# Causal attention plus top-2 expert feed-forward over one shared layernorm

A Trainium2 kernel in raw Bass, and a series of changes to it. Each change is traced through the code, then its result is given.

`layernorm_and_router` normalises 64 token tiles in units of four through four-deep rings `x4` and `xn4`, stores them to `xn_dram` and forms router logits. `route` picks two experts per token, `experts` runs the feed-forward over expert slots, and `attention_and_sum` walks 64 units of one batch and one head pair, adding the gathered expert rows into `ot[q]` and storing one output tile per unit after the first eight. Each phase is one or two blocks in which the engines run their own instruction streams, with most iterations in hardware `Fori` loops. Order between engines comes mostly from `Count` objects, whose `wait` asks for `n * self.per + (self.start + k)` on one semaphore. Because `n` may be a loop value, the same expression serves every iteration, and a threshold of zero passes at once.

## The inputs

The reference program's inputs, by name, type and shape:

~~~text
L0_attn_x: float32 [8, 1024, 256]
L0_attn_w_qkv: float32 [256, 16, 192]
L0_attn_w_out: float32 [16, 64, 256]
L0_ffn_wg: float32 [256, 8]
L0_ffn_w1: float32 [8, 256, 1024]
L0_ffn_b1: float32 [8, 1024]
L0_ffn_w2: float32 [8, 1024, 256]
L0_ffn_b2: float32 [8, 256]
~~~

## The kernel

This version passes the check below. Parts that the changes do not touch are left out, as marked.

~~~python
from contextlib import ExitStack
import numpy as np
import concourse.bass as bass
from concourse import mybir
F32, F32R, BF16 = mybir.dt.float32, mybir.dt.float32r, mybir.dt.bfloat16
U32 = mybir.dt.uint32
ALU, ACT, AX = mybir.AluOpType, mybir.ActivationFunctionType, mybir.AxisListType
P = 128
BATCH, SEQ, MODEL = 8, 1024, 256
TOKENS = BATCH * SEQ
TILES = TOKENS // P
MC = MODEL // P
HEADS, HDIM = 16, 64
PAIRS = HEADS // 2
QT = SEQ // P
EXPERTS, TOPK, HIDDEN = 8, 2, 1024
CAP = TOPK * TOKENS // EXPERTS
SLOTS = EXPERTS * CAP
HC = HIDDEN // P
EPS = 1e-5
QSCALE = HDIM ** -0.5
MASKED = -0.7 * 3.3895314e38
# ... lines 23 to 25 left out
    def wait(self, eng, n, k):
        eng.wait_ge(self.sem, n * self.per + (self.start + k))
def apart(eng, sem):
    eng.sem_inc(sem, 1)
def constants(nc, ctx):
    t = {}
    for name, dt in (("ident", F32), ("identb", BF16), ("mask", BF16), ("upper", BF16), ("ones", BF16)):
        t[name] = ctx.enter_context(nc.sbuf_tensor(name, [P, P], dt))
    with ExitStack() as tmp:
        s_set, s_done = (tmp.enter_context(nc.semaphore(n)) for n in ("s_const_set", "s_const"))
        block = tmp.enter_context(nc.Block())
        @block.gpsimd
        def _(g):
            g.memset(t["ident"][:], 0.0)
            g.memset(t["identb"][:], 0.0)
            g.memset(t["mask"][:], 0.0)
            g.memset(t["ones"][:], 1.0)
            g.memset(t["upper"][:], 1.0).then_inc(s_set, 1)
            g.wait_ge(s_set, 1)
            for name in ("ident", "identb"):
                g.affine_select(t[name][:], t[name][:], [[-1, P]], ALU.not_equal, 1.0, base=0, channel_multiplier=1)
            g.affine_select(t["mask"][:], t["mask"][:], [[-1, P]], ALU.is_ge, MASKED, base=0, channel_multiplier=1)
            g.affine_select(t["upper"][:], t["upper"][:], [[1, P]], ALU.is_gt, 0.0, base=0,
                            channel_multiplier=-1).then_inc(s_done, 1)
            g.wait_ge(s_done, 1)
    return t
def layernorm_and_router(nc, k, x, wg, xn_dram, logits):
    UT, RING = 4, 4
    UNITS = TILES // UT
    ROUNDS = UNITS // RING
    CU = RING // 2
    CT = CU * UT
    COLS = P // UT
    xv = x.rearrange("b s m -> (b s) m").rearrange("(u t p) m -> u p t m", t=UT, p=P)
    xnv = xn_dram.rearrange("(u t p) m -> u p t m", t=UT, p=P)
    with ExitStack() as c:
        sb = lambda n, s, d=F32: c.enter_context(nc.sbuf_tensor(n, s, d))
        ps = lambda n, s: c.enter_context(nc.psum_tensor(n, s, F32))
        sem = lambda n: c.enter_context(nc.semaphore(n))
        two = lambda f: [f(i) for i in range(2)]
        x4 = [sb(f"x4_{i}", [P, UT, MODEL]) for i in range(RING)]
        xn4 = [sb(f"xn4_{i}", [P, UT, MODEL]) for i in range(RING)]
        xT = two(lambda i: sb(f"xT_{i}", [P, UT * MC, P]))
        stats = two(lambda i: sb(f"stats_{i}", [P, CT, 6]))
        mv = two(lambda i: sb(f"mv_{i}", [P, CT, 2]))
        root = two(lambda i: sb(f"root_{i}", [P, CT]))
        guess, sq = sb("guess", [P, CT]), sb("sq", [P, CT])
        rstd = two(lambda i: sb(f"rstd_{i}", [P, CT]))
        wg_sb = sb("wg_sb", [P, MC, COLS])
        lT = two(lambda i: sb(f"lT_{i}", [P, P]))
        eps = sb("eps", [P, 1])
        pT = two(lambda i: ps(f"pT_{i}", [P, 2, 512]))
        pL = two(lambda i: ps(f"pL_{i}", [P, P]))
        pG = two(lambda i: ps(f"pG_{i}", [P, UT, COLS]))
        s_wg, s_wz, s_eps, s_apart = sem("s_wg"), sem("s_wz"), sem("s_eps"), sem("s_apart_ln")
        in_ = [Count(sem(f"s_in{i}"), 16) for i in range(RING)]
        out_ = [Count(sem(f"s_out{i}"), 16) for i in range(RING)]
        stat = Count(sem("s_stat"), 1)
        norm = Count(sem("s_norm"), 1)
        normp = Count(sem("s_normp"), 1)
        tr = Count(sem("s_tr"), 1, RING)
        trc = Count(sem("s_trc"), 1)
        lg = Count(sem("s_lg"), 1)
        lgc = Count(sem("s_lgc"), 1)
        gt = Count(sem("s_gt"), 1)
        gtc = Count(sem("s_gtc"), 1)
        aggr = Count(sem("s_aggr"), 1)
        rooted = Count(sem("s_root"), 1)
        refine = Count(sem("s_refine"), 5)
        block = c.enter_context(nc.Block())
        DVE_TILES, POOL_TILES = range(UT - 1), range(UT - 1, UT)
        def normalise(e, q, tiles, done):
            h, at = q // CU, q % CU * UT
            for t in tiles:
                ins = e.tensor_scalar(xn4[q][:, t, :], x4[q][:, t, :], mv[h][:, at + t, 0:1],
                                      rstd[h][:, at + t:at + t + 1], ALU.subtract, ALU.mult)
            ins.then_inc(done.sem, 1)
        def rounds(eng, body, end):
            body(0, True, False)
            with eng.Fori(1, ROUNDS - 1 if end else ROUNDS) as i:
                body(i, False, False)
            if end:
                body(ROUNDS - 1, False, True)
        @block.sync
        def _(e):
            e.dma_start(x4[0][:], xv[0]).then_inc(in_[0].sem, 16)
            e.wait_ge(s_wz, 1)
            e.dma_start(wg_sb[:, :, 0:EXPERTS], wg.rearrange("(c p) n -> p c n", p=P)).then_inc(s_wg, 16)
            for q in range(1, RING):
                e.dma_start(x4[q][:], xv[q]).then_inc(in_[q].sem, 16)
            def body(i, first, last):
                for q in range(RING):
                    u = i * RING + q
                    norm.wait(e, u, 1)
                    apart(e, s_apart)
                    normp.wait(e, u, 1)
                    apart(e, s_apart)
                    if not last:
                        e.dma_start(x4[q][:], xv[bass.ds(u + RING, 1)].rearrange("u p t m -> (u p) t m")).then_inc(in_[q].sem, 16)
                    e.dma_start(xnv[bass.ds(u, 1)].rearrange("u p t m -> (u p) t m"), xn4[q][:]).then_inc(out_[q].sem, 16)
            rounds(e, body, True)
            for q in range(RING):
                out_[q].wait(e, ROUNDS - 1, 16)
        @block.vector
        def _(e):
            e.memset(eps[:], EPS).then_inc(s_eps, 1)
            e.memset(wg_sb[:], 0.0).then_inc(s_wz, 1)
            def aggregate(u, q):
                h, at = q // CU, q % CU * UT
                stat.wait(e, u, 1)
                apart(e, s_apart)
                for t in range(at, at + UT):
                    ins = e.bn_aggr(mv[h][:, t, :], stats[h][:, t, :])
                if q % CU == CU - 1:
                    ins.then_inc(aggr.sem, 1)
            def invert(n, h):
                def step(ins, j):
                    ins.then_inc(refine.sem, 1)
                    if j < 5:
                        refine.wait(e, n, j)
                rooted.wait(e, n, 1)
                step(e.reciprocal(guess[:], root[h][:]), 1)
                step(e.tensor_tensor(sq[:], guess[:], guess[:], ALU.mult), 2)
                step(e.scalar_tensor_tensor(sq[:], mv[h][:, :, 1], EPS, sq[:], ALU.add, ALU.mult), 3)
                step(e.tensor_scalar(sq[:], sq[:], -0.5, 1.5, ALU.mult, ALU.add), 4)
                step(e.tensor_tensor(rstd[h][:], guess[:], sq[:], ALU.mult), 5)
            def finish(n, h, first):
                invert(n, h)
                refine.wait(e, n, 5)
                for b in range(CU):
                    q = h * CU + b
                    if not first:
                        out_[q].wait(e, n // 2 - 1 if isinstance(n, int) else (n - h) // 2 - 1, 16)
                        tr.wait(e, n * CU + b - RING, 1)
                    normalise(e, q, DVE_TILES, norm)
            def body(i, first, last):
                for q in range(RING):
                    u = i * RING + q
                    in_[q].wait(e, i, 16)
                    h, at = q // CU, q % CU * UT
                    for t in range(UT):
                        ins = e.bn_stats(stats[h][:, at + t, :], x4[q][:, t, :])
                    ins.then_inc(stat.sem, 1)
                    if q % CU == 0 and not (first and q == 0):
                        finish(2 * i + h - 1, 1 - h, first or (h == 0 and isinstance(i, int) and i == 1))
                    if q % CU == 0 and not first:
                        normp.wait(e, u - RING + CU - 1, 1)
                    aggregate(u, q)
            rounds(e, body, False)
            finish(2 * ROUNDS - 1, 1, False)
        @block.gpsimd
        def _(e):
            def body(i, first, last):
                for q in range(RING):
                    u = i * RING + q
                    refine.wait(e, 2 * i + q // CU, 5)
                    apart(e, s_apart)
                    if not first:
                        out_[q].wait(e, i - 1, 16)
                        apart(e, s_apart)
                        tr.wait(e, u - RING, 1)
                        apart(e, s_apart)
                    normalise(e, q, POOL_TILES, normp)
            rounds(e, body, False)
        @block.scalar
        def _(e):
            e.wait_ge(s_eps, 1)
            def sqrt(n, h):
                aggr.wait(e, n, 1)
                e.activation(root[h][:], mv[h][:, :, 1], ACT.Sqrt, bias=eps[:, 0:1]).then_inc(rooted.sem, 1)
            def take(u, b):
                lg.wait(e, u, 1)
                e.activation(lT[b][:], pL[b][:], ACT.Copy).then_inc(lgc.sem, 1)
            def keep(u, b):
                gt.wait(e, u, 1)
                apart(e, s_apart)
                e.activation(logits[:, bass.ds(u * UT, UT), :], pG[b][:, :, 0:EXPERTS], ACT.Copy).then_inc(gtc.sem, 1)
            def body(i, first, last):
                for q in range(RING):
                    u, b = i * RING + q, q % 2
                    if q % CU == 0 and not (last and q >= CU):
                        sqrt(2 * i + q // CU + 1, 1 - q // CU)
                    if not (first and q == 0):
                        take(u - 1, 1 - b)
                    tr.wait(e, u, 1)
                    for h in range(2):
                        ins = e.activation(xT[b][:, 4 * h:4 * h + 4, :].rearrange("p a b -> p (a b)"), pT[b][:, h, :], ACT.Copy)
                    ins.then_inc(trc.sem, 1)
                    if not (first and q == 0):
                        keep(u - 1, 1 - b)
            sqrt(0, 0)
            rounds(e, body, True)
            take(UNITS - 1, 1)
            keep(UNITS - 1, 1)
        @block.tensor
        def _(e):
            e.sem_inc(tr.sem, RING)
            e.wait_ge(s_wg, 16)
            def transposes(u, q, first):
# ... lines 225 to 259 left out
def route(nc, k, logits, pick, slot_token):
    E = EXPERTS
    SLOT_TILES = SLOTS // P
    with ExitStack() as c:
        sb = lambda n, s, d=F32: c.enter_context(nc.sbuf_tensor(n, s, d))
        sem = lambda n: c.enter_context(nc.semaphore(n))
# ... lines 266 to 277 left out
        GT = 2
        GROUPS, MARKS = TILES // GT, GT * TOPK
# ... lines 280 to 285 left out
        pW, pN = (c.enter_context(nc.psum_tensor(n, [P, TOPK, E, TILES], F32)) for n in ("pW", "pN"))
        pS = c.enter_context(nc.psum_tensor("pS", [P, SLOT_TILES], F32))
# ... lines 288 to 297 left out
        def _(e):
            small = {"allow_small_or_imprecise_dtypes": True}
            e.iota(ramp[:], [[0, TILES], [-1, E]], base=E, channel_multiplier=0, **small).then_inc(s_iota, 1)
            e.iota(column[:], [[0, MARKS], [1, P]], base=0, channel_multiplier=0, **small)
            e.iota(token[:], [[P, TILES]], base=0, channel_multiplier=1, **small).then_inc(s_iota, 1)
# ... lines 303 to 370 left out
        def _(e):
            e.wait_ge(s_max, 1)
            e.activation(ex[:].rearrange("p a b -> p (a b)"), w[:].rearrange("p a b -> p (a b)"), ACT.Exp).then_inc(s_exp, 1)
            e.wait_ge(s_iota, 2)
            def puts(i, first):
                for b in range(2):
                    g = 2 * i + b
                    if not first:
                        added.wait(e, g - 2, 1)
                        apart(e, s_apart[1])
                    high_.wait(e, g, 1)
                    apart(e, s_apart[1])
                    for t in range(GT):
                        ms = slice(t * TOPK, (t + 1) * TOPK)
                        ins = e.activation(put[b][:, ms, :], at_high[b][:, ms, :], ACT.Copy,
                                           scale=token[:, bass.ds(g * GT + t, 1)])
                    ins.then_inc(put_.sem, 1)
            puts(0, True)
            with e.Fori(1, GROUPS // 2) as i:
                puts(i, False)
        @block.tensor
        def _(e):
            for j in range(TOPK):
                e.wait_ge(s_hot, j + 1)
                flat = lambda t: t[:, j].rearrange("p e t -> p (e t)")
                e.matmul(flat(pW), k["upper"][:], flat(hot), start=True, stop=True)
                ins = e.matmul(flat(pN), k["ones"][:], flat(hot), start=True, stop=True)
            ins.then_inc(s_cnt, 1)
            def add(i, first, last):
                for b in range(2):
                    g = 2 * i + b
                    low_.wait(e, g, 1)
                    put_.wait(e, g, 1)
                    for m in range(MARKS):
                        ins = e.matmul(pS[:], at_low[b][:, m, :], put[b][:, m, :], start=(first and b == 0 and m == 0),
                                       stop=(last and b == 1 and m == MARKS - 1))
                    ins.then_inc(added.sem, 1)
            add(0, True, False)
            with e.Fori(1, GROUPS // 2 - 1) as i:
                add(i, False, False)
            add(GROUPS // 2 - 1, False, True)
def experts(nc, k, xn_dram, slot_token, w1, b1, w2, b2, y_dram):
    GS = 512
    GROUPS = SLOTS // GS
    PER = CAP // GS
    GT = GS // P
    with ExitStack() as c:
        sb = lambda n, s, d=F32: c.enter_context(nc.sbuf_tensor(n, s, d))
        ps = lambda n, s: c.enter_context(nc.psum_tensor(n, s, F32))
        sem = lambda n: c.enter_context(nc.semaphore(n))
# ... lines 421 to 456 left out
        NE = EXPERTS // 2
# ... lines 458 to 467 left out
        def _(e):
            def load_w(x, q):
                e.dma_start(w1r[:], row(w1v, x).rearrange("e p c h -> (e p) c h")).then_inc(wload.sem, 16)
                e.dma_start(w2r[:], row(w2v, x).rearrange("e p c h -> (e p) c h")).then_inc(wload.sem, 16)
                e.dma_start(b2c[q][:], row(b2, x).to_broadcast([P, MODEL])).then_inc(wload.sem, 16)
            load_w(0, 0)
            e.dma_start(b1r[:], b1.rearrange("e (h p) -> (e h) p", p=P)).then_inc(s_b1, 16)
            def body(i, first, last):
                for par in range(2):
                    x = 2 * i + par
                    for g in range(PER):
                        sg, q = PER * x + g, g % 2
                        if g == 0 and not (last and par == 1):
                            wlo.wait(e, x, 2)
                            if not (first and par == 0):
                                apart(e, s_apart[1])
                                yv.wait(e, sg, 0)
                            apart(e, s_apart[1])
                            load_w(x + 1, 1 - par)
                        for t in range(GT):
                            if first and par == 0 and g == 0:
                                continue
                            yv.wait(e, sg - 1, t + 1)
                            apart(e, s_apart[1])
                            e.dma_start(row(yv_d, (sg - 1) * GT + t).rearrange("s p m -> (s p) m"), yb[t][:]).then_inc(yst[t].sem, 16)
            loop(e, body)
            for t in range(GT):
                yv.wait(e, GROUPS - 1, t + 1)
                e.dma_start(yv_d[(GROUPS - 1) * GT + t], yb[t][:]).then_inc(yst[t].sem, 16)
            for t in range(GT):
                yst[t].wait(e, GROUPS - 1, 16)
# ... lines 499 to 591 left out
        def _(e):
            def rows(sg, q, first=False):
                tX.wait(e, sg, 1)
                if not first:
                    fH.wait(e, sg - 2, HC)
                for m in range(MC):
                    ins = e.activation(xh[q][:, m, :], pX[m][:], ACT.Copy)
                ins.then_inc(xhi.sem, 1)
            e.wait_ge(s_b1t, 1)
            e.activation(b1T[:], pY[0][:, 0:EXPERTS * HC], ACT.Copy).then_inc(s_b1c0, 1)
            rows(0, 0, True)
            def body(i, first, last):
                for par in range(2):
                    x = 2 * i + par
                    e.wait_ge(s_b1c0, 1)
                    e.activation(b1c[par][:], b1T[:, bass.ds(x * HC, HC)], ACT.Copy).then_inc(bias.sem, 1)
                    bias.wait(e, x, 1)
                    for g in range(PER):
                        sg, q = PER * x + g, g % 2
                        start = first and par == 0 and g == 0
                        for hc in range(HC):
                            fH.wait(e, sg, hc + 1)
                            if not (start and hc < 2):
                                hlo.wait(e, sg, hc - 1)
                            e.activation(h32[hc % 2][:], pH[hc % 4][:], ACT.Relu, bias=b1c[par][:, hc:hc + 1]).then_inc(rl.sem, 1)
                            rl.wait(e, sg, hc + 1)
                            if hc == 0 and not (first and par == 0 and g < 2):
                                fY.wait(e, sg - 2, GT)
                            e.activation(hh[q][:, hc, :], h32[hc % 2][:], ACT.Copy).then_inc(hhi.sem, 1)
                            if hc == 2 and not (last and par == 1 and g == PER - 1):
                                rows(sg + 1, (g + 1) % 2, start)
            loop(e, body)
# ... lines 624 to 630 left out
            def split(x, q, j):
                raw, hi, lo = ((w1r, w1h[q], w1l[q]), (w2r, w2h[q], w2l[q]))[j]
                whi.wait(e, x, j + 1)
                e.tensor_tensor(lo[:], raw[:], hi[:].bitcast(F32), ALU.subtract).then_inc(wlo.sem, 1)
# ... lines 635 to 661 left out
def attention_and_sum(nc, k, x, xn_dram, w_qkv, w_out, pick, y_dram, out):
    UNITS = BATCH * PAIRS
    STEPS, LAG, RING = 2 * QT, 3, 4
    HALF = 512
    HT = HALF // P
    GQ = 2 * P
    GROUPS = SEQ // GQ
    AHEAD = QT + 1
    width = lambda s: (s // 2 + 1) * P
    shift = lambda s: P if width(s) == HALF + P else 0
    CH = [[b for b in (min(HT, s // 2 + 1), s // 2 + 1 - HT) if b > 0] for s in range(STEPS)]
    FIRST_CH = [sum(len(x) for x in CH[:s]) for s in range(STEPS + 1)]
    CHUNKS = FIRST_CH[STEPS]
    assert all(FIRST_CH[4 * g] % 2 == 0 for g in range(GROUPS + 1)) and STEPS % RING == 0
    STEP_OF = {"q0": 0, "q1": 1, "k0": 1, "k1": 2, "v0": 3, "xn": 4, "t0": 6, "v1": 7, "o0": 8, "t1": 9, "o1": 10,
               "o2": 11, "o3": 12}
    FULL = sorted(STEP_OF, key=STEP_OF.get)
    BEFORE = [p for p in FULL if p[0] in "qkvt"]
    FIRST = [p for p in FULL if p[0] != "o"]
    TAIL = [p for p in FULL if p[0] == "o"]
    SHORT = 2 * HT
    BANK_OF = {p: i % 3 if STEP_OF[p] < SHORT else 2 for i, p in enumerate(FULL)}
    assert all(STEP_OF[p] >= 1 for p in FULL if BANK_OF[p] == 1)
    BY_ACT = {"q0", "q1", "k0", "k1", "v0", "v1", "xn"}
    BY_DVE = {"q0", "q1", "k0", "k1", "t0", "t1", "xn", "o0", "o1", "o2", "o3"}
    def pieces(n):
        if isinstance(n, int):
            return BEFORE if n < 0 else FIRST if n == 0 else TAIL if n >= UNITS - 1 else FULL
        return FULL
    class Pieces:
# ... lines 692 to 694 left out
        def wait(self, eng, n, name=None):
            if isinstance(n, int):
                v = sum(self.of(pieces(m)) for m in range(-1, n))
            else:
                v = n * self.of(FULL) + (self.of(BEFORE) + self.of(FIRST) - self.of(FULL))
            if name is not None:
                names = pieces(n)
                v = v + self.of(names[:names.index(name) + 1])
            eng.wait_ge(self.sem, v)
    with ExitStack() as c:
        sb = lambda n, s, d=F32: c.enter_context(nc.sbuf_tensor(n, s, d))
        ps = lambda n, s: c.enter_context(nc.psum_tensor(n, s, F32))
        sem = lambda n: c.enter_context(nc.semaphore(n))
# ... lines 708 to 725 left out
        S = two(lambda i: ps(f"S{i}", [P, SEQ]))
        T = two(lambda i: ps(f"T{i}", [P, HALF]))
        O = ps("O", [P, GQ])
# ... lines 729 to 748 left out
        with ExitStack() as pre:
            psem = lambda n: pre.enter_context(nc.semaphore(n))
# ... lines 751 to 759 left out
            def _(e):
                for t in range(AHEAD):
                    if t >= 4:
                        e.wait_ge(s_tr, t - 3)
                    e.dma_start(ring[t % 4], xnv[t]).then_inc(s_xn[t % 4], 16)
                    if t == 1:
                        e.dma_start(wr[:].rearrange("p c h d -> p c (h d)"), wv[0]).then_inc(s_w0, 16)
                        e.dma_start(wo_raw, wov).then_inc(s_wo, 16)
                        e.dma_start(res[:, 0:QT, :], x[0].rearrange("(t p) m -> p t m", p=P)).then_inc(s_res0, 16)
                e.wait_ge(s_res0, 16)
            @block.tensor
            def _(e):
                for t in range(AHEAD):
                    e.wait_ge(s_xn[t % 4], 16 * (t // 4 + 1))
                    if t >= 4:
                        e.wait_ge(s_lo, t - 3)
                    for m in range(MC):
                        ins = e.transpose(bank[t % 4][:, m * P:(m + 1) * P], ring[t % 4][:, m * P:(m + 1) * P], k["ident"][:])
                    ins.then_inc(s_tr, 1)
            @block.scalar
            def _(e):
                for t in range(AHEAD):
                    e.wait_ge(s_tr, t + 1)
                    e.activation(flat(xnh[:, t]), bank[t % 4][:, 0:MODEL], ACT.Copy).then_inc(s_hi, 1)
            @block.vector
            def _(e):
                for t in range(AHEAD):
                    e.wait_ge(s_hi, t + 1)
                    e.tensor_tensor(flat(xnl[:, t]), bank[t % 4][:, 0:MODEL], flat(xnh[:, t]).bitcast(F32),
                                    ALU.subtract).then_inc(s_lo, 1)
                e.wait_ge(s_wohi, 1)
                e.tensor_tensor(wol[:], wo_raw, woh[:].bitcast(F32), ALU.subtract).then_inc(s_wolo, 1)
            @block.gpsimd
            def _(e):
                e.wait_ge(s_w0, 16)
                split_weights(e, s_w0hi, lambda: e.wait_ge(s_w0hi, 1), s_w0lo)
                e.wait_ge(s_wo, 16)
                e.tensor_scalar(woh[:], wo_raw, 1.0, 1.0, ALU.mult, ALU.mult).then_inc(s_wohi, 1)
        score = Count(sem("s_score"), STEPS)
        negmax = Count(sem("s_negmax"), STEPS)
        expd = Count(sem("s_expd"), STEPS)
        recip = Count(sem("s_recip"), STEPS)
        scaled = Count(sem("s_scaled"), STEPS)
        turned = Count(sem("s_turned"), CHUNKS)
        kept = two(lambda i: Count(sem(f"s_kept{i}"), CHUNKS // 2))
        pv = Count(sem("s_pv"), GROUPS)
        ohi, olo = Count(sem("s_ohi"), GROUPS), Count(sem("s_olo"), GROUPS)
        filled = Pieces(sem("s_filled"), set(FULL))
        act = Pieces(sem("s_act"), BY_ACT)
        dve = Pieces(sem("s_dve"), BY_DVE)
        dup = Count(sem("s_dup"), 64)
        wload = Count(sem("s_wload_a"), 16)
        whi, wlo = Count(sem("s_whi_a"), 1), Count(sem("s_wlo_a"), 1)
        xload = Count(sem("s_xload"), 16)
        rload = Count(sem("s_rload"), 16)
        picked = Count(sem("s_picked"), 1)
        ygot = Count(sem("s_ygot"), 32)
        sum1, sum2, summed = (Count(sem(f"s_sum{i}"), 1) for i in range(3))
        stored = two(lambda i: Count(sem(f"s_stored{i}"), 16))
        s_apart = {n: sem(f"s_apart_{n}") for n in ("sp", "pool", "act")}
        ytail = sem("s_ytail")
        block = c.enter_context(nc.Block())
        def units(eng, unit):
            def pair(j, early, first=False, last=False):
                for q in range(2):
                    unit(2 * j + q, q, j, early, first and q == 0, last and q == 1)
            pair(0, True, first=True)
            with eng.Fori(1, QT // 2) as j:
                pair(j, True)
            with eng.Fori(QT // 2, UNITS // 2 - 1) as j:
                pair(j, False)
            pair(UNITS // 2 - 1, False, last=True)
        def lagged(n, q, s):
            return (n, q, s - LAG) if s >= LAG else (n - 1, 1 - q, s - LAG + STEPS)
        def group_at(n, q, s):
            for d in range(2):
                for g in range(GROUPS):
                    part = s + d * STEPS - (4 * g + 3 + LAG + 1)
                    if 0 <= part <= g:
                        return (n - d, (q + d) % 2, g, part)
            return None
        real = lambda n: not (isinstance(n, int) and n < 0)
        exists = lambda n: not (isinstance(n, int) and not 0 <= n < UNITS)
        @block.sync
        def _(e):
            def load_w(n):
                e.dma_start(wr[:].rearrange("p c h d -> p c (h d)"),
                            row(wv, n % PAIRS).rearrange("g p c d -> (g p) c d")).then_inc(wload.sem, 16)
            def double(n, q):
                act.wait(e, n, "q1")
                apart(e, s_apart["sp"])
                dve.wait(e, n, "q1")
                apart(e, s_apart["sp"])
                for t in (qh, ql):
                    e.dma_start(t[q][0][HDIM:P, :].bitcast(F32), t[q][0][0:HDIM, :].bitcast(F32)).then_inc(dup.sem, 16)
                    e.dma_start(t[q][1][0:HDIM, :].bitcast(F32), t[q][1][HDIM:P, :].bitcast(F32)).then_inc(dup.sem, 16)
            load_w(1)
            double(-1, 0)
            wlo.wait(e, 0, 1)
            load_w(2)
            def unit(n, q, j, early, first, last):
                if not last:
                    if not first:
                        filled.wait(e, n - 1, "xn")
                        apart(e, s_apart["sp"])
                    e.dma_start(xnt[:], row(xnv, (n + AHEAD) % TILES).rearrange("t p m -> (t p) m")).then_inc(xload.sem, 16)
                    double(n, 1 - q)
                    if not (isinstance(n, int) and n > 1):
                        wlo.wait(e, n + 1, 1)
                        apart(e, s_apart["sp"])
                        load_w(n + 3)
                if not early:
                    summed.wait(e, n - QT, 1)
                    apart(e, s_apart["sp"])
                    e.dma_start(row(outv, n - QT).rearrange("t p m -> (t p) m"), ot[q][:]).then_inc(stored[q].sem, 16)
                if not (isinstance(n, int) and n > 1):
                    e.dma_start(flat(res[:, bass.ds((n + QT) % (2 * QT), 1), :]),
                                row(xv, (n + QT) % TILES).rearrange("t p m -> (t p) m")).then_inc(rload.sem, 16)
            units(e, unit)
            for t in range(QT):
                m = UNITS - QT + t
                summed.wait(e, m, 1)
                e.dma_start(outv[m], ot[m % 2][:]).then_inc(stored[m % 2].sem, 16)
            for q in range(2):
                stored[q].wait(e, TILES // 2 - 1, 16)
        @block.tensor
        def _(e):
            def project(n, name):
                W = work_bank(name)
                w, f = "qkv".index(name[0]), int(name[1])
                if name == "q0" and real(n):
                    wlo.wait(e, n, 1)
                i = 0
                t0 = ((n + 1) // PAIRS) % 2 * QT + f * HT
                for m in range(MC):
                    for ws, xs in ((wh, xnh), (wh, xnl), (wl, xnh)):
                        ins = e.matmul(W, ws[:, m, w].rearrange("p h d -> p (h d)"), xs[:, bass.ds(t0, HT), m, :],
                                       start=(i == 0), stop=(i == 3 * MC - 1))
                        i += 1
                return ins
            def turn_v(name):
                W = work_bank(name)
                for b in range(HT):
                    ins = e.transpose(W[:, b * P:(b + 1) * P], vT[:, b * P:(b + 1) * P], k["ident"][:])
                return ins
            def turn_xn(n):
                xload.wait(e, n, 16)
                W = work_bank("xn")
                for m in range(MC):
                    ins = e.transpose(W[:, m * P:(m + 1) * P], xnt[:, m * P:(m + 1) * P], k["ident"][:])
                return ins
            def out_project(n, q, j):
                W = work_bank(f"o{j}")
# ... lines 913 to 920 left out
            def work(n, q, name):
                before = pieces(n)[:pieces(n).index(name)]
                same = [x for x in before if BANK_OF[x] == BANK_OF[name]]
                prev = same[-1] if same else None
                if prev is not None or (BANK_OF[name] == 2 and real(n)) or (isinstance(n, int) and n == 0):
                    if prev is None or prev in BY_ACT:
                        act.wait(e, n, prev)
# ... lines 928 to 937 left out
                else:
                    ins = out_project(n - 1, 1 - q, int(name[1]))
                ins.then_inc(filled.sem, 1)
            def scores(n, q, s, first):
# ... lines 942 to 965 left out
            def turn_p(n, q, s):
                scaled.wait(e, n, s + 1)
                for i, blocks in enumerate(CH[s]):
                    ch = FIRST_CH[s] + i
                    if not (isinstance(n, int) and n == 0 and ch < 2):
                        kept[ch % 2].wait(e, n, ch // 2)
                    for b in range(blocks):
# ... lines 973 to 975 left out
            def values(n, q, g, part):
                if part == 0:
                    for i in range(2):
                        kept[i].wait(e, n, FIRST_CH[4 * g + 4] // 2)
                    if g == 0:
                        dve.wait(e, n - 1, "t1")
                    if not (isinstance(n, int) and n == 0 and g == 0):
                        olo.wait(e, n, g)
                KT = 2 * g + 2
# ... lines 985 to 1016 left out
        def keep(e, n, s, parity):
            i, h = s // 2, s % 2
            g = i // 2
            for x, blocks in enumerate(CH[s]):
                ch = FIRST_CH[s] + x
                if ch % 2 != parity:
                    continue
                if s % 4 < 2 and not (isinstance(n, int) and n == 0 and g < 2):
                    pv.wait(e, n, g - 1)
                turned.wait(e, n, ch + 1)
# ... lines 1027 to 1031 left out
        def _(e):
# ... lines 1033 to 1041 left out
            def work(n, q, name):
                filled.wait(e, n, name)
                W = work_bank(name)
# ... lines 1045 to 1050 left out
                else:
                    cols = slice(int(name[1]) * HALF, (int(name[1]) + 1) * HALF)
                    dst, scale = (qh, QSCALE) if name[0] == "q" else (kk, 1.0)
                    for h in range(2):
# ... lines 1055 to 1083 left out
        def _(e):
# ... lines 1085 to 1088 left out
            def work(n, q, name):
# ... lines 1090 to 1093 left out
                W = work_bank(name)
# ... lines 1095 to 1098 left out
                elif name[0] == "t":
                    f = int(name[1])
                    ins = e.tensor_copy(flat(vv[1 - q][:, f * HT:(f + 1) * HT, :]), W)
                elif name[0] == "o":
                    if name == "o0" and real(n - 1 if isinstance(n, int) else n):
                        rload_wait(n)
                    at = ((n - 1) // PAIRS) % 2 * QT + 2 * int(name[1])
                    r = flat(res[:, bass.ds(at, 2), :])
                    ins = e.tensor_tensor(r, W, r, ALU.add)
                else:
                    cols = slice(int(name[1]) * HALF, (int(name[1]) + 1) * HALF)
                    for h in range(2):
                        hs, other = slice(h * HDIM, (h + 1) * HDIM), slice((1 - h) * HDIM, (2 - h) * HDIM)
# ... lines 1112 to 1117 left out
                ins.then_inc(dve.sem, 1)
            def rload_wait(n):
                if isinstance(n, int):
                    if n >= 2:
                        rload.wait(e, min(n - 2, UNITS - 2 - 1), 16)
                else:
                    rload.wait(e, n - 2, 16)
            for name in BEFORE:
                if name in BY_DVE:
                    work(-1, 1, name)
            def behind(n, q, s):
                n_, q_, s_ = lagged(n, q, s)
                if exists(n_):
                    keep(e, n_, s_, 1)
            def group(n, q, s):
                g = group_at(n, q, s)
                if g and exists(g[0]) and g[2] == g[3]:
                    m, p_, g_, _ = g
                    ohi.wait(e, m, g_ + 1)
                    cols = slice(g_ * GQ, (g_ + 1) * GQ)
                    e.tensor_tensor(ol[p_][:, cols], O[:], oh[p_][:, cols].bitcast(F32), ALU.subtract).then_inc(olo.sem, 1)
            def unit(n, q, j, early, first, last):
                for s in range(STEPS):
                    i = s % RING
                    score.wait(e, n, s + 1)
                    off, w = shift(s), width(s)
                    e.tensor_reduce(negm[:, i:i + 1], S[s % 2][:, off:off + w], AX.X, ALU.max,
                                    negate=True).then_inc(negmax.sem, 1)
                    if s:
                        reciprocal(n, s - 1)
                    elif not first:
                        reciprocal(n - 1, STEPS - 1)
                    behind(n, q, s)
                    for name in pieces(n):
                        if STEP_OF[name] == s and name in BY_DVE:
                            work(n, q, name)
                    group(n, q, s)
            units(e, unit)
            reciprocal(UNITS - 1, STEPS - 1)
            for s in range(LAG + GROUPS):
                behind(UNITS, 0, s)
                group(UNITS, 0, s)
            for name in TAIL:
                work(UNITS, 0, name)
        @block.gpsimd
        def _(e):
            def split(n):
                filled.wait(e, n, "v1")
                apart(e, s_apart["pool"])
                wload.wait(e, n + 1, 16)
                apart(e, s_apart["pool"])
                split_weights(e, whi.sem, lambda: whi.wait(e, n + 1, 1), wlo.sem)
            def choose(m):
                if not (isinstance(m, int) and m == 0):
                    summed.wait(e, m - 1, 1)
                e.tensor_copy(sel[:], pick[:, bass.ds(m, 1), :].rearrange("p t c -> p (t c)")).then_inc(picked.sem, 1)
            def fetch(m, j):
                picked.wait(e, m, 1)
                apart(e, s_apart["pool"])
                e.indirect_dma_start(yg[j][:], None, y_dram,
                                     bass.IndirectOffsetOnAxis(ap=sel[:, j:j + 1], axis=0)).then_inc(ygot.sem, 16)
            def weigh(m):
                ygot.wait(e, m, 32)
                apart(e, s_apart["pool"])
                for j in range(TOPK):
                    ins = e.tensor_scalar(yg[j][:], yg[j][:], sel[:, 2 + j:3 + j].bitcast(F32), 1.0, ALU.mult, ALU.mult)
                ins.then_inc(sum1.sem, 1)
            def add(m):
                sum1.wait(e, m, 1)
                e.tensor_tensor(yg[0][:], yg[0][:], yg[1][:], ALU.add).then_inc(sum2.sem, 1)
            def total(n, q):
                m = n - QT
                sum2.wait(e, m, 1)
                apart(e, s_apart["pool"])
                if not (isinstance(m, int) and m < 2):
                    stored[q].wait(e, (m - q) // 2 - 1, 16)
                    apart(e, s_apart["pool"])
                dve.wait(e, n if not isinstance(n, int) else min(n, UNITS), "o3")
                e.tensor_tensor(ot[q][:], flat(res[:, bass.ds(m % (2 * QT), 1), :]), yg[0][:], ALU.add).then_inc(summed.sem, 1)
            split(-1)
            def unit(n, q, j, early, first, last):
                for s in range(STEPS):
                    i = s % RING
                    recip.wait(e, n, s + 1)
                    apart(e, s_apart["pool"])
                    e.tensor_scalar(pr[i][:, 0:width(s)], pr[i][:, 0:width(s)], rinv[:, i:i + 1], 1.0,
                                    ALU.mult, ALU.mult).then_inc(scaled.sem, 1)
                    if s == STEP_OF["v1"] + 1 and not (isinstance(n, int) and n > 1):
                        split(n)
                    if not early:
                        if s == 0:
                            choose(n - QT)
                        elif s in (1, 3):
                            fetch(n - QT, s // 2)
                        elif s == 5:
                            weigh(n - QT)
                        elif s == 6:
                            add(n - QT)
                        elif s == max(14, STEP_OF["o3"]):
                            total(n, q)
            units(e, unit)
            for t in range(QT):
                m = UNITS - QT + t
                choose(m)
                fetch(m, 0)
                fetch(m, 1)
                weigh(m)
                add(m)
                total(UNITS + t, t % 2)
def program(nc, x, w_qkv, w_out, wg, w1, b1, w2, b2, out):
    xn_dram = nc.dram_tensor("xn", (TOKENS, MODEL), F32).ap()
    y_dram = nc.dram_tensor("y", (SLOTS, MODEL), F32).ap()
    with ExitStack() as c:
        k = constants(nc, c)
        pick = c.enter_context(nc.sbuf_tensor("pick", [P, TILES, 4], U32))
        with ExitStack() as c1:
            slot_token = c1.enter_context(nc.sbuf_tensor("slot_token", [P, SLOTS // P], U32))
            with ExitStack() as c2:
                logits = c2.enter_context(nc.sbuf_tensor("logits", [P, TILES, EXPERTS], F32))
                layernorm_and_router(nc, k, x, wg, xn_dram, logits)
                route(nc, k, logits, pick, slot_token)
            experts(nc, k, xn_dram, slot_token, w1, b1, w2, b2, y_dram)
        attention_and_sum(nc, k, x, xn_dram, w_qkv, w_out, pick, y_dram, out)
_INS = ["L0_attn_x", "L0_attn_w_qkv", "L0_attn_w_out", "L0_ffn_wg", "L0_ffn_w1", "L0_ffn_b1", "L0_ffn_w2", "L0_ffn_b2"]
def kernel(**inputs):
    import concourse.bacc as bacc
    from concourse.bass_utils import run_bass_kernel_spmd
    nc = bacc.Bacc("TRN2", target_bir_lowering=False, num_devices=1)
    arrays, args = {}, []
    for name in _INS:
        a = np.ascontiguousarray(inputs[name])
        arrays[f"in_{name}"] = a
        args.append(nc.dram_tensor(f"in_{name}", a.shape, mybir.dt.from_np(a.dtype), kind="ExternalInput").ap())
    out = nc.dram_tensor("out", (BATCH, SEQ, MODEL), F32, kind="ExternalOutput").ap()
# ... lines 1252 to 1255 left out
~~~

## The check

Each version is built for the chip and then run in the instruction-level simulator with its race detector on. The run must end, and the outputs must be finite and agree with the reference within bounds. A version can fail by a data race (a PSUM bank conflict among them), a semaphore race, a deadlock, NaN or inf, wrong values, a read of memory that it has not written, or a refusal by the build. The simulator fills memory that was never written with NaN and refuses most reads of bytes that still belong to an earlier tile.

## Change 1, to the kernel above

~~~diff
--- before.py
+++ after.py
@@ -79,7 +79,7 @@
         pG = two(lambda i: ps(f"pG_{i}", [P, UT, COLS]))
         s_wg, s_wz, s_eps, s_apart = sem("s_wg"), sem("s_wz"), sem("s_eps"), sem("s_apart_ln")
         in_ = [Count(sem(f"s_in{i}"), 16) for i in range(RING)]
-        out_ = [Count(sem(f"s_out{i}"), 16) for i in range(RING)]
+        out_ = [Count(sem(f"s_out{i}"), 16, 16) for i in range(RING)]
         stat = Count(sem("s_stat"), 1)
         norm = Count(sem("s_norm"), 1)
         normp = Count(sem("s_normp"), 1)
@@ -109,6 +109,8 @@
         @block.sync
         def _(e):
             e.dma_start(x4[0][:], xv[0]).then_inc(in_[0].sem, 16)
+            for q in range(RING):
+                e.sem_inc(out_[q].sem, 16)
             e.wait_ge(s_wz, 1)
             e.dma_start(wg_sb[:, :, 0:EXPERTS], wg.rearrange("(c p) n -> p c n", p=P)).then_inc(s_wg, 16)
             for q in range(1, RING):
@@ -814,8 +816,9 @@
         rload = Count(sem("s_rload"), 16)
         picked = Count(sem("s_picked"), 1)
         ygot = Count(sem("s_ygot"), 32)
-        sum1, sum2, summed = (Count(sem(f"s_sum{i}"), 1) for i in range(3))
-        stored = two(lambda i: Count(sem(f"s_stored{i}"), 16))
+        sum1, sum2 = (Count(sem(f"s_sum{i}"), 1) for i in range(2))
+        summed = Count(sem("s_summed"), 1, 1)
+        stored = two(lambda i: Count(sem(f"s_stored{i}"), 16, 16))
         s_apart = {n: sem(f"s_apart_{n}") for n in ("sp", "pool", "act")}
         ytail = sem("s_ytail")
         block = c.enter_context(nc.Block())
@@ -853,6 +856,8 @@
                 for t in (qh, ql):
                     e.dma_start(t[q][0][HDIM:P, :].bitcast(F32), t[q][0][0:HDIM, :].bitcast(F32)).then_inc(dup.sem, 16)
                     e.dma_start(t[q][1][0:HDIM, :].bitcast(F32), t[q][1][HDIM:P, :].bitcast(F32)).then_inc(dup.sem, 16)
+            for t in stored:
+                e.sem_inc(t.sem, 16)
             load_w(1)
             double(-1, 0)
             wlo.wait(e, 0, 1)
@@ -1168,8 +1173,7 @@
                 apart(e, s_apart["pool"])
                 split_weights(e, whi.sem, lambda: whi.wait(e, n + 1, 1), wlo.sem)
             def choose(m):
-                if not (isinstance(m, int) and m == 0):
-                    summed.wait(e, m - 1, 1)
+                summed.wait(e, m - 1, 1)
                 e.tensor_copy(sel[:], pick[:, bass.ds(m, 1), :].rearrange("p t c -> p (t c)")).then_inc(picked.sem, 1)
             def fetch(m, j):
                 picked.wait(e, m, 1)
@@ -1189,11 +1193,11 @@
                 m = n - QT
                 sum2.wait(e, m, 1)
                 apart(e, s_apart["pool"])
-                if not (isinstance(m, int) and m < 2):
-                    stored[q].wait(e, (m - q) // 2 - 1, 16)
-                    apart(e, s_apart["pool"])
+                stored[q].wait(e, (m - q) // 2 - 1, 16)
+                apart(e, s_apart["pool"])
                 dve.wait(e, n if not isinstance(n, int) else min(n, UNITS), "o3")
                 e.tensor_tensor(ot[q][:], flat(res[:, bass.ds(m % (2 * QT), 1), :]), yg[0][:], ALU.add).then_inc(summed.sem, 1)
+            e.sem_inc(summed.sem, 1)
             split(-1)
             def unit(n, q, j, early, first, last):
                 for s in range(STEPS):
~~~

The change gives `out_`, `stored` and `summed` a nonzero start, adds one `sem_inc` of that size for each, renames the semaphore of `summed`, and drops the first-tile guards in `choose` and `total`. Two things are to be checked: whether every wait on these counts matches its start plus the completions it names, and whether each `sem_inc` is ordered against the later increments of the same semaphore.

Before round r refills `xn4[q]`, `finish` and gpsimd ask `out_[q]` for (r - 1) * 16 + 32: the `sem_inc` plus r stores. The half of round 0 handled inside the loop asks for 16, the `sem_inc` alone. The closing wait asks for 80, which is 16 plus four stores. On `stored`, `total` asks for 16 plus 16 per earlier store of that buffer, and sync closes at 528, 16 plus 32 stores. On `summed`, `choose(m)` asks for m + 1 and sync for m + 2: the `sem_inc` plus m, and plus m + 1, totals. The dropped guards tested for Python integers, and tiles 0 and 1 carry loop values.

The `out_` and `stored` increments stand on sync ahead of every store on those semaphores. The Trainium skill's page "PSUM — Partial Sum Buffer" says semaphore operations execute on the sequencer itself, and that sequencer issues the stores afterwards. On gpsimd, tile 0's `choose` waits for `summed` at 1, which only the `sem_inc` supplies, before the first `total` can issue.

Verdict: it passes the check.

Result: the version passed the check.

## Change 2, on top of change 1

~~~diff
--- before.py
+++ after.py
@@ -79,7 +79,7 @@
         pG = two(lambda i: ps(f"pG_{i}", [P, UT, COLS]))
         s_wg, s_wz, s_eps, s_apart = sem("s_wg"), sem("s_wz"), sem("s_eps"), sem("s_apart_ln")
         in_ = [Count(sem(f"s_in{i}"), 16) for i in range(RING)]
-        out_ = [Count(sem(f"s_out{i}"), 16, 16) for i in range(RING)]
+        out_ = [Count(sem(f"s_out{i}"), 16) for i in range(RING)]
         stat = Count(sem("s_stat"), 1)
         norm = Count(sem("s_norm"), 1)
         normp = Count(sem("s_normp"), 1)
@@ -109,8 +109,6 @@
         @block.sync
         def _(e):
             e.dma_start(x4[0][:], xv[0]).then_inc(in_[0].sem, 16)
-            for q in range(RING):
-                e.sem_inc(out_[q].sem, 16)
             e.wait_ge(s_wz, 1)
             e.dma_start(wg_sb[:, :, 0:EXPERTS], wg.rearrange("(c p) n -> p c n", p=P)).then_inc(s_wg, 16)
             for q in range(1, RING):
~~~

The change returns the `out_` counts to a start of zero and removes the sync block's `sem_inc` on them, leaving the starts of `summed` and `stored` in place. Two things are to be checked: whether every `out_[q].wait` threshold equals what the named stores alone deliver, and whether `summed` and `stored` still have starts that match their own `sem_inc` calls.

Only sync's store of `xn4[q]` now increments `out_[q].sem`, 16 per round. Before round r refills the buffer, `finish` asks for (r - 1) * 16 + 16, and gpsimd's `out_[q].wait(e, i - 1, 16)` asks for the same 16 * r, so the stores of rounds 0 to r - 1 must all have completed. For the half of round 0 that `finish` handles inside the loop, the index is -1 and the threshold 0; it passes at once, and neither `xn4[2]` nor `xn4[3]` has a store pending. The closing wait asks for 3 * 16 + 16 = 64, exactly four stores.

`summed` is still built with start 1, and gpsimd still adds 1 before `split(-1)`. Sync's wait for tile m asks for m + 2, the `sem_inc` plus m + 1 totals; `choose(m)` asks for m + 1, the `sem_inc` plus m totals. `stored` keeps start 16, and sync adds 16 to each before `load_w(1)`. `total` asks for 16 plus 16 per earlier store, and the closing wait for 528, which is 16 plus 32 stores.

Verdict: it passes the check.

Result: the version passed the check.

## Change 3, to the kernel above

~~~diff
--- before.py
+++ after.py
@@ -1189,11 +1189,11 @@
                 m = n - QT
                 sum2.wait(e, m, 1)
                 apart(e, s_apart["pool"])
-                if not (isinstance(m, int) and m < 2):
-                    stored[q].wait(e, (m - q) // 2 - 1, 16)
-                    apart(e, s_apart["pool"])
+                stored[q].wait(e, (m - q) // 2 - 1, 16)
+                apart(e, s_apart["pool"])
                 dve.wait(e, n if not isinstance(n, int) else min(n, UNITS), "o3")
                 e.tensor_tensor(ot[q][:], flat(res[:, bass.ds(m % (2 * QT), 1), :]), yg[0][:], ALU.add).then_inc(summed.sem, 1)
+            e.sem_inc(summed.sem, 1)
             split(-1)
             def unit(n, q, j, early, first, last):
                 for s in range(STEPS):
~~~

The change removes the guard around `stored[q].wait` in `total` and adds one `sem_inc` on `summed` before `split(-1)`, with both counts still starting at zero. Two things are to be checked: whether `stored[q].wait` asks for a reachable value on the first two tiles, and whether sync's `summed.wait` returns only after `total` has written the `ot[q]` to be stored.

For tiles 0 and 1 the index `(m - q) // 2 - 1` is -1, so `stored[q].wait` asks for -16 + 16 = 0 and passes at once. The removed guard never skipped the wait either: these tiles belong to `eng.Fori(QT // 2, UNITS // 2 - 1)`, where `m` is not a Python integer. This place behaves as it did.

`summed` starts at zero, and sync's `summed.wait(e, n - QT, 1)` asks for m + 1, meant as m + 1 totals. The `sem_inc` before `split(-1)` supplies one of them, so tile 0's wait, for 1, is met before any `total`. In unit 8 sync's preceding wait is `wlo.wait(e, n + 1, 1)`, served by gpsimd's `split(n)` at step 8. `total` stands at step 14, behind "o3" of step 12. Sync issues the store from `ot[0]` while gpsimd has never written that buffer, so the DMA reads unwritten memory.

The surplus also lets `choose(m)` pass one total early. That first matters for tile 1, in unit 9, after this store.

Verdict: it reads memory that it has not written, or goes out of bounds.

Result: the version read memory that it had not written, or went out of bounds.

~~~text
RuntimeError: Attempt to read data for sbuf tensor ot0 (id: 143) accessed memory that's uninitialized
~~~
